# A change to a kernel

A Trainium2 kernel in Tile for eight cores. Each change is traced through the code before it is run; then its result is given, and at the end why.

## The inputs

From the reference program:

~~~python
kernel_name = 'mk_adaln_d1_jaxref_r8_32c2e7'
~~~

The reference program's inputs, by name, type and shape, before any split over the cores:

~~~text
L0_attn_hidden_states: bfloat16 [2, 1024, 256]
L0_attn_c_attn_w: bfloat16 [256, 768]
L0_attn_c_attn_b: bfloat16 [768]
L0_attn_c_proj_w: bfloat16 [256, 256]
L0_attn_c_proj_b: bfloat16 [256]
L0_attn_cam_gate: bfloat16 [128]
L0_attn_cam_w0: bfloat16 [1]
L0_attn_cam_w1: bfloat16 [1]
L0_ffn_proj1: bfloat16 [1024, 256]
L0_ffn_proj1_bias: bfloat16 [1024]
L0_ffn_proj2: bfloat16 [256, 1024]
L0_ffn_proj2_bias: bfloat16 [256]
L0_ffn_gate_w: bfloat16 [256, 8]
L0_c: bfloat16 [2, 256]
L0_wmod: bfloat16 [256, 1536]
~~~

## The kernel

This version passes the check below.

~~~python
import concourse.bass as bass
from concourse import mybir
from concourse.masks import make_identity
BF = mybir.dt.bfloat16
F32 = mybir.dt.float32
HF = mybir.dt.float16
ALU = mybir.AluOpType
ACT = mybir.ActivationFunctionType
AX = mybir.AxisListType
ENG = mybir.EngineType
P = 128
EPS = 1e-5
SCALE = 0.25
def input_shard_spec():
    return {"L0_attn_hidden_states": ("core_a", None, None), "L0_c": ("core_a", None)}
class Op:
    def __init__(self, name, engs, reads, writes, fn):
        self.name, self.engs, self.reads, self.writes, self.fn = name, engs, reads.split(), writes.split(), fn
def program(K):
    ops = []
    ps = K.psum = {}
    G = K.G = {}
    def op(name, engs, reads, writes, fn):
        ops.append(Op(name, engs, reads, writes, fn))
    def bank(name, shape, dt=F32):
        ps[name] = (shape, dt)
    def B(name):
        return K.bank(name)
    def copy(e, out, in_):
        if e == "A":
            K.s.copy(out=out, in_=in_)
        else:
            K.e(e).tensor_copy(out=out, in_=in_)
    def scl(e, out, in_, col):
        if e == "A":
            K.s.activation(out, in_, ACT.Copy, scale=col)
        elif e == "V":
            K.v.tensor_scalar(out, in_, col, None, ALU.mult)
        else:
            K.g.tensor_scalar(out, in_, col, 0.0, ALU.mult, ALU.add)
    def diag(name, out, row, col, reads, writes):
        op(name, {"G": 0.339, "V": 0.13}, reads, writes, lambda e: scl(e, out(), row(), col()))
    op("ec", {"A": 0.095}, "D:c TE", "ec", lambda e: K.s.activation(K.ec[:], K.cT[:], ACT.Exp, scale=-1.0))
    op("ec1", {"V": 0.07}, "ec", "ec1", lambda e: K.v.tensor_scalar(K.ec[:], K.ec[:], 1.0, None, ALU.add))
    op("ec2", {"V": 0.081}, "ec1", "ec2", lambda e: K.v.reciprocal(K.ec[:], K.ec[:]))
    op("sc", {"V": 0.071}, "ec2", "sc", lambda e: K.v.tensor_tensor(K.sc[:], K.cT[:], K.ec[:], ALU.mult))
    def cols_mm(psn, o, lhs, off, n, rhs):
        for j in range(n):
            for k in range(2):
                K.t.matmul(B(psn)[:, o + j : o + j + 1], lhsT=lhs[:, k, off + j * P : off + (j + 1) * P], rhs=rhs[:, k : k + 1], start=(k == 0), stop=(k == 1))
    bank("pca", [P, 2])
    bank("psa", [P, 2])
    bank("psB", [P, 10])
    bank("qb", [P, 2])
    op("pca", {"T": 0.09}, "sc D:ca", "pca", lambda e: cols_mm("pca", 0, K.wm, 256, 2, K.sc))
    op("ca1", {"V": 0.067}, "pca", "ca1", lambda e: K.v.tensor_scalar(K.ca1[:], B("pca")[:], 1.0, None, ALU.add))
    op("csA", {"V": 0.07}, "ca1", "csA", lambda e: K.v.tensor_scalar(K.csA[:], K.ca1[:], SCALE, None, ALU.mult))
    op("psa", {"T": 0.09}, "sc D:sa", "psa", lambda e: cols_mm("psa", 0, K.wm, 0, 2, K.sc))
    op("saB", {"V": 0.067}, "psa", "saB", lambda e: K.v.tensor_copy(out=K.saB[:], in_=B("psa")[:]))
    for k in range(4):
        for i in range(2):
            n = 2 * k + i
            op(f"bn{n}", {"V": 0.335}, f"D:x{k}", f"st{n}", lambda e, n=n: K.v.bn_stats(out=K.st[:, n, :], in_=K.xs[:, n, :]))
            op(f"ag{n}", {"V": 0.075}, f"st{n}", f"mv{n}", lambda e, n=n: K.v.bn_aggr(out=K.mv[:, n, :], in_=K.st[:, n, :]))
        kk = slice(2 * k, 2 * k + 2)
        op(f"ln{k}", {"A": 0.188}, f"mv{2*k} mv{2*k+1} TL", f"lr{k}", lambda e, kk=kk: K.s.activation(K.rs[:, kk], K.mv[:, kk, 1], ACT.Ln, bias=K.epst[:]))
        op(f"ex{k}", {"A": 0.095}, f"lr{k} TE", f"rs{k}", lambda e, kk=kk: K.s.activation(K.rs[:, kk], K.rs[:, kk], ACT.Exp, scale=-0.5))
        if k:
            op(f"nm{k}", {"V": 0.071}, f"rs{k}", f"nmr{k}", lambda e, kk=kk: K.v.scalar_tensor_tensor(K.nmr[:, kk], K.mv[:, kk, 0], -1.0, K.rs[:, kk], ALU.mult, ALU.mult))
        for i in range(2):
            n = 2 * k + i
            def norm(e, n=n, k=k):
                if k == 0:
                    K.v.tensor_scalar(K.xn[:, n, :], K.xs[:, n, :], K.mv[:, n, 0:1], K.rs[:, n : n + 1], ALU.subtract, ALU.mult)
                elif e == "A":
                    K.s.activation(K.xn[:, n, :], K.xs[:, n, :], ACT.Identity, scale=K.rs[:, n : n + 1], bias=K.nmr[:, n : n + 1])
                else:
                    K.e(e).tensor_scalar(K.xn[:, n, :], K.xs[:, n, :], K.rs[:, n : n + 1], K.nmr[:, n : n + 1], ALU.mult, ALU.add)
            op(f"nr{n}", {"V": 0.256} if k == 0 else {"V": 0.256, "G": 0.527, "A": 0.36}, f"rs{k}" if k == 0 else f"nmr{k}", f"xn{n}", norm)
        bank(f"xp{k}", [P, 2, 2, P], HF)
        for i in range(2):
            def tp(e, k=k, i=i):
                for ee in range(2):
                    K.t.transpose(B(f"xp{k}")[:, ee, i, :], K.xn[:, 2 * k + i, ee * P : (ee + 1) * P], K.identh[:])
            op(f"tp{2*k+i}", {"T": 0.14}, f"xn{2*k+i}", f"xp{k}", tp)
        op(f"xe{k}", {"A": 0.478, "V": 0.36}, f"xp{k}", f"xT{k}", lambda e, k=k: copy(e, K.xnT[:, :, k * 256 : (k + 1) * 256], B(f"xp{k}")[:].rearrange("p e a b -> p e (a b)")))
    op("tab1", {"A": 1.283}, "", "TL TT", lambda e: K.s.preload_act_table_set("exp_and_others"))
    for ee in range(2):
        op(f"wq{ee}", {"G": 0.445, "A": 0.4, "V": 0.256}, "ca1 D:Wq", f"Wq{ee}", lambda e, ee=ee: scl(e, K.Wq[:, ee, :], K.W[:, ee, 0:256], K.ca1[:, ee : ee + 1]))
    bank("wkp", [P, 2, 2, P], BF)
    def wkt(e):
        for k in range(2):
            for ee in range(2):
                K.t.transpose(B("wkp")[:, k, ee, :], K.W[:, ee, 256 + k * P : 256 + (k + 1) * P], K.ident[:])
    op("wkt", {"T": 0.27}, "D:Wk", "wkp", wkt)
    op("wke", {"A": 0.478, "V": 0.36}, "wkp", "WkT", lambda e: copy(e, K.WkT[:], B("wkp")[:]))
    op("qb", {"T": 0.09}, "saB D:Wq", "qb", lambda e: cols_mm("qb", 0, K.W, 0, 2, K.saB))
    op("bq", {"V": 0.071}, "qb D:ab", "bq", lambda e: K.v.tensor_tensor(K.bq[:], B("qb")[:], K.abT[:, 0:2], ALU.add))
    for k in range(2):
        bank(f"qp{k}", [P, 256])
        def qt(e, k=k):
            for ee in range(2):
                K.t.matmul(B(f"qp{k}")[:], lhsT=K.Wq[:, ee, k * P : (k + 1) * P], rhs=K.xnT[:, ee, 0:256], start=(ee == 0), stop=(ee == 1))
        def qe(e, k=k):
            if e == "A":
                K.s.activation(K.QT[:, k, :], B(f"qp{k}")[:], ACT.Identity, bias=K.bq[:, k : k + 1])
            else:
                K.v.tensor_scalar(K.QT[:, k, :], B(f"qp{k}")[:], K.bq[:, k : k + 1], None, ALU.add)
        op(f"qt{k}", {"T": 0.26}, "Wq0 Wq1 xT0" + (" mx100" if k else ""), f"qp{k}", qt)
        op(f"qe{k}", {"A": 0.358, "V": 0.392}, f"qp{k} bq", f"QT{k}", qe)
        if k == 0:
            for ee in range(2):
                bank(f"gp{ee}", [P, 256])
                op(f"gp{ee}", {"T": 0.131}, "WkT QT0", f"gp{ee}", lambda e, ee=ee: K.t.matmul(B(f"gp{ee}")[:], lhsT=K.WkT[:, 0, ee, :], rhs=K.QT[:, 0, :], start=True, stop=True))
                op(f"ge{ee}", {"A": 0.358, "V": 0.392}, f"gp{ee} csA", f"G1{ee}", lambda e, ee=ee: scl(e, K.G1[:, ee, :], B(f"gp{ee}")[:], K.csA[:, ee : ee + 1]))
            score_ops("1", op, bank, K, B)
    def psB(e):
        cols_mm("psB", 0, K.wm, 512, 2, K.sc)
        cols_mm("psB", 4, K.wm, 768, 4, K.sc)
        cols_mm("psB", 2, K.wm, 1280, 2, K.sc)
        cols_mm("psB", 8, K.W, 512, 2, K.saB)
    op("psB", {"T": 0.49}, "sc saB D:wmB D:Wv", "psB", psB)
    op("gab", {"V": 0.073}, "psB", "gab", lambda e: K.v.tensor_copy(out=K.gab[:], in_=B("psB")[:, 0:8]))
    op("cv", {"V": 0.071}, "psB D:ab", "cv", lambda e: K.v.tensor_tensor(K.cv[:], B("psB")[:, 8:10], K.abT[:, 4:6], ALU.add))
    sm = {"G": 0.199, "V": 0.073}
    op("sg1", sm, "gab", "sg1", lambda e: K.e(e).tensor_scalar(K.sg[:], K.gab[:], 0.0, 2.0, ALU.is_ge, ALU.mult))
    op("sg2", sm, "sg1", "sg2", lambda e: K.e(e).tensor_scalar(K.sg[:], K.sg[:], -1.0, 0.0, ALU.add, ALU.add))
    op("ga1", sm, "sg2 gab", "ga1", lambda e: K.e(e).tensor_tensor(K.gabs[:], K.gab[:], K.sg[:], ALU.mult))
    op("ga2", {"V": 0.077}, "ga1", "gabs", lambda e: K.v.scalar_tensor_tensor(K.gabs[:], K.gabs[:], 0.25, K.sg[:], ALU.max, ALU.mult))
    for n in range(4):
        diag(f"gad{n}", lambda n=n: K.gad[:, n, :], lambda: K.ident[:], lambda n=n: K.gabs[:, n : n + 1], "gabs", f"gad{n}")
    for n in range(2):
        diag(f"cvb{n}", lambda n=n: K.cvb[:, n, :], lambda: K.ones[:], lambda n=n: K.cv[:, n : n + 1], "cv", f"cvb{n}")
    op("b2g", {"G": 0.146, "V": 0.071}, "gabs D:b2", "b2g", lambda e: K.e(e).tensor_tensor(K.b2g[:], K.b2T[:], K.gabs[:, 2:4], ALU.mult))
    for n in range(2):
        diag(f"b2d{n}", lambda n=n: K.b2d[:, n, :], lambda: K.ident[:], lambda n=n: K.b2g[:, n : n + 1], "b2g", f"b2d{n}")
    for n in range(2):
        op(f"wvc{n}", {"G": 0.339, "V": 0.13, "A": 0.25}, "ca1 D:Wv", f"WvC{n}", lambda e, n=n: scl(e, K.WvC[:, n, :], K.W[:, n, 512:640], K.ca1[:, n : n + 1]))
    op("gatef", {"G": 0.124, "V": 0.069}, "D:gate", "gatef", lambda e: K.e(e).tensor_copy(out=K.gatef[:], in_=K.gateT[:]))
    op("gcv", {"G": 0.144, "V": 0.069}, "cv gatef", "gcv", lambda e: K.e(e).tensor_tensor(K.gcv[:], K.cv[:, 0:1], K.gatef[:], ALU.mult))
    op("lw1", {"G": 0.151, "V": 0.07}, "D:w01", "lw1", lambda e: K.e(e).tensor_scalar(K.lw[:], K.w01[:, 1:2], 0.5, 0.0, ALU.mult, ALU.add))
    op("lw2", {"G": 0.142, "V": 0.07}, "lw1", "lw2", lambda e: K.e(e).tensor_tensor(K.lw[:], K.lw[:], K.w01[:, 0:1], ALU.add))
    op("lw3", {"A": 0.094}, "lw2 TE", "lw3", lambda e: K.s.activation(K.lw[:], K.lw[:], ACT.Exp, scale=-1.0))
    op("lw4", {"V": 0.07}, "lw3", "lw4", lambda e: K.v.tensor_scalar(K.lw[:], K.lw[:], 1.0, None, ALU.add))
    op("lw5", {"V": 0.075}, "lw4", "lw", lambda e: K.v.reciprocal(K.lw[:], K.lw[:]))
    op("wkl", {"V": 0.196, "G": 0.6}, "lw WkT", "WkTl", lambda e: scl(e, K.WkTl[:], K.WkT[:, 0], K.lw[:]))
    op("mB1", {"V": 0.07, "G": 0.15}, "gab", "mB1", lambda e: K.e(e).tensor_copy(out=K.mB[:, 0:2], in_=K.gab[:, 4:6]))
    op("mB2", {"V": 0.07, "G": 0.2}, "gab", "mB2", lambda e: K.e(e).tensor_scalar(K.mB[:, 2:4], K.gab[:, 6:8], 1.0, 0.0, ALU.add, ALU.add))
    op("rebase", {"G": 0.3}, "D:W2r", "every", lambda e: K.g.memset(K.every[:, :, :, 0:1], 0.0))
    soft_ops("1", op, bank, K, B, copy)
    for h in range(2):
        bank(f"v1{h}", [P, 4, P])
        def v1(e, h=h):
            for tt in range(4):
                for ee in range(2):
                    K.t.matmul(B(f"v1{h}")[:, tt, :], lhsT=K.xnT[:, ee, (4 * h + tt) * P : (4 * h + tt + 1) * P], rhs=K.WvC[:, ee, :], start=(ee == 0), stop=(ee == 1))
        op(f"v1{h}", {"T": 0.526}, f"xT{2*h} xT{2*h+1} WvC0 WvC1", f"v1{h}", v1)
        op(f"v1e{h}", {"A": 0.478, "V": 0.598}, f"v1{h}", f"V1{h}", lambda e, h=h: copy(e, K.V1[:, 4 * h : 4 * h + 4, 0:P], B(f"v1{h}")[:]))
    for j in range(2):
        bank(f"cx1{j}", [P, 129])
        bank(f"zp{j}", [P, P], HF)
        for h in range(2):
            def cx(e, j=j, h=h):
                for tt in range(4 * h, 4 * h + 4):
                    K.t.matmul(B(f"cx1{j}")[:], lhsT=K.PT["1", j][:, tt, :], rhs=K.V1[:, tt, 0:129], start=(tt == 0), stop=(tt == 7))
            op(f"cx1{j}{h}", {"T": 0.266}, f"PT1{j}{h} V1{h}", f"cx1{j}", cx)
        op(f"r1{j}", {"V": 0.071}, f"cx1{j}", f"r1{j}", lambda e, j=j: K.v.reciprocal(K.rr["1", j][:], B(f"cx1{j}")[:, 128:129]))
        op(f"z{j}", {"V": 0.258, "A": 0.25}, f"r1{j} cx1{j}", f"z{j}", lambda e, j=j: scl(e, K.z[j][:], B(f"cx1{j}")[:, 0:128], K.rr["1", j][:]))
        op(f"zp{j}", {"T": 0.066}, f"z{j}", f"zp{j}", lambda e, j=j: K.t.transpose(B(f"zp{j}")[:], K.z[j][:], K.identh[:]))
        op(f"th{j}", {"A": 0.344}, f"zp{j} gcv gatef TT", f"TT{j}", lambda e, j=j: K.s.activation(K.TT[j][:], B(f"zp{j}")[:], ACT.Tanh, bias=K.gcv[:], scale=K.gatef[:]))
    bank("wps", [P, 2, 256])
    bank("gaP", [P, 256])
    bank("gbP", [P, 256])
    bank("crp", [P, 256])
    def wps(e):
        for ee in range(2):
            for k in range(2):
                K.t.matmul(B("wps")[:, ee, :], lhsT=K.WvT[:, k, ee * P : (ee + 1) * P], rhs=K.Wp[:, k, :], start=(k == 0), stop=(k == 1))
    op("gaP", {"T": 0.131}, "gad0 gad1", "gaP", lambda e: K.t.matmul(B("gaP")[:], lhsT=K.ones[:], rhs=K.gad[:, 0:2, :], start=True, stop=True))
    op("gae", {"A": 0.264, "V": 0.3}, "gaP", "gaB", lambda e: copy(e, K.gaB[:, 0:256], B("gaP")[:]))
    op("wps", {"T": 0.526}, "D:WvT D:Wp gaB", "wps", wps)
    for ee in range(2):
        op(f"wvp{ee}", {"V": 0.396}, "wps gaB ca1", f"Wvp{ee}", lambda e, ee=ee: K.v.scalar_tensor_tensor(K.Wvp[:, ee, :], B("wps")[:, ee, :], K.ca1[:, ee : ee + 1], K.gaB[:, 0:256], ALU.mult, ALU.mult))
    for q in range(4):
        bank(f"v2{q}", [P, 2, 256])
        def v2(e, q=q):
            for i in range(2):
                for ee in range(2):
                    K.t.matmul(B(f"v2{q}")[:, i, :], lhsT=K.xnT[:, ee, (2 * q + i) * P : (2 * q + i + 1) * P], rhs=K.Wvp[:, ee, :], start=(ee == 0), stop=(ee == 1))
        op(f"v2{q}", {"T": 0.526}, f"Wvp0 Wvp1 xT{q}", f"v2{q}", v2)
        op(f"v2e{q}", {"A": 0.478, "V": 0.598}, f"v2{q}", f"V2{q}", lambda e, q=q: copy(e, K.V2[:, 2 * q : 2 * q + 2, 0:256], B(f"v2{q}")[:]))
    op("gbP", {"T": 0.131}, "gad2 gad3", "gbP", lambda e: K.t.matmul(B("gbP")[:], lhsT=K.ones[:], rhs=K.gad[:, 2:4, :], start=True, stop=True))
    op("gbe", {"A": 0.264, "V": 0.3}, "gbP", "gbB", lambda e: copy(e, K.gaB[:, 256:512], B("gbP")[:]))
    for n in range(4):
        op(f"w2{n}", {"G": 1.04, "V": 0.56}, "D:W2r gbB", f"W2T{n}", lambda e, n=n: K.e(e).tensor_tensor(K.W2T[:, 2 * n : 2 * n + 2, :], K.W2r[:, 2 * n : 2 * n + 2, :], K.gaB[:, 256:512].unsqueeze(1).to_broadcast([P, 2, 256]), ALU.mult))
    def crp(e):
        for k in range(2):
            K.t.matmul(B("crp")[:], lhsT=K.cvb[:, k, :], rhs=K.Wp[:, k, :], start=(k == 0), stop=False)
        K.t.matmul(B("crp")[:], lhsT=K.ones[0:1, :], rhs=K.rows[0:1, 1024:1280], start=False, stop=True)
    op("crp", {"T": 0.5}, "cvb0 cvb1 D:Wp D:pb", "crp", crp)
    op("crs", {"A": 0.264, "V": 0.3}, "crp", "crS", lambda e: copy(e, K.crow[:], B("crp")[:]))
    op("crow", {"G": 0.681, "V": 0.33}, "crS gaB", "crow", lambda e: K.e(e).tensor_tensor(K.crow[:], K.crow[:], K.gaB[:, 0:256], ALU.mult))
    for j in range(2):
        op(f"xr{j}", {"G": 0.623, "V": 0.33}, "crow", f"xres{j}", lambda e, j=j: K.e(e).tensor_tensor(K.xres[:, j, :], K.xs[:, j, :], K.crow[:], ALU.add))
    for j in range(2):
        js = slice(j * P, (j + 1) * P)
        for ee in range(2):
            bank(f"pg{j}{ee}", [P, P])
            def base(e, j=j, ee=ee, js=js):
                for k in range(2):
                    K.t.matmul(B(f"pg{j}{ee}")[:], lhsT=K.WkT[:, k, ee, :], rhs=K.QT[:, k, js], start=(k == 0), stop=False)
            op(f"pb{j}{ee}", {"T": 0.131}, f"WkT QT0 QT1 z{j}", f"pg{j}{ee}", base)
            op(f"pe{j}{ee}", {"T": 0.066}, f"WkTl TT{j}", f"pg{j}{ee}", lambda e, j=j, ee=ee: K.t.matmul(B(f"pg{j}{ee}")[:], lhsT=K.WkTl[:, ee, :], rhs=K.TT[j][:], start=False, stop=True))
            op(f"g2{j}{ee}", {"V": 0.258, "A": 0.251}, f"pg{j}{ee} csA", f"G2{j}{ee}", lambda e, j=j, ee=ee, js=js: scl(e, K.G2[:, ee, js], B(f"pg{j}{ee}")[:], K.csA[:, ee : ee + 1]))
    score_ops("2", op, bank, K, B)
    soft_ops("2", op, bank, K, B, copy)
    op("tab2", {"A": 1.283}, "", "TT TE TG", lambda e: K.s.preload_act_table_set("gelu_and_others"))
    for j in range(2):
        bank(f"cx2{j}", [P, 257])
        for h in range(2):
            def cx2(e, j=j, h=h):
                for tt in range(4 * h, 4 * h + 4):
                    K.t.matmul(B(f"cx2{j}")[:], lhsT=K.PT["2", j][:, tt, :], rhs=K.V2[:, tt, 0:257], start=(tt == 0), stop=(tt == 7))
            op(f"cx2{j}{h}", {"T": 0.53}, f"PT2{j}{h} V2{2*h} V2{2*h+1}", f"cx2{j}", cx2)
        op(f"r2{j}", {"V": 0.071}, f"cx2{j}", f"r2{j}", lambda e, j=j: K.v.reciprocal(K.rr["2", j][:], B(f"cx2{j}")[:, 256:257]))
        op(f"x1{j}", {"V": 0.396}, f"r2{j} cx2{j} xres{j}", f"x1{j}", lambda e, j=j: K.v.scalar_tensor_tensor(K.x1[j][:], B(f"cx2{j}")[:, 0:256], K.rr["2", j][:], K.xres[:, j, :], ALU.mult, ALU.add))
        op(f"bnF{j}", {"V": 0.335}, f"x1{j}", f"stF{j}", lambda e, j=j: K.v.bn_stats(out=K.stF[j][:], in_=K.x1[j][:]))
        op(f"agF{j}", {"V": 0.075}, f"stF{j}", f"mvF{j}", lambda e, j=j: K.v.bn_aggr(out=K.mvF[j][:], in_=K.stF[j][:]))
        op(f"ve{j}", {"V": 0.069}, f"mvF{j}", f"ve{j}", lambda e, j=j: K.v.tensor_scalar(K.ve[j][:], K.mvF[j][:, 1:2], EPS, None, ALU.add))
        op(f"pw{j}", {"G": 0.505}, f"ve{j}", f"rsF{j}", lambda e, j=j: K.g.tensor_tensor(K.rsF[j][:], K.ve[j][:], K.mhalf[:], ALU.pow))
        op(f"h2{j}", {"V": 0.323}, f"rsF{j} x1{j}", f"h2{j}", lambda e, j=j: K.v.tensor_scalar(K.h2[j][:], K.x1[j][:], K.mvF[j][:, 0:1], K.rsF[j][:], ALU.subtract, ALU.mult))
        for ee in range(2):
            bank(f"hp{j}{ee}", [P, P], HF)
            op(f"hp{j}{ee}", {"T": 0.066}, f"h2{j}", f"hp{j}{ee}", lambda e, j=j, ee=ee: K.t.transpose(B(f"hp{j}{ee}")[:], K.h2[j][:, ee * P : (ee + 1) * P], K.identh[:]))
            def ht(e, j=j, ee=ee):
                sc_, bi = K.mB[:, 2 + ee : 3 + ee], K.mB[:, ee : ee + 1]
                if e == "A":
                    K.s.activation(K.h2T[j][:, ee, :], B(f"hp{j}{ee}")[:], ACT.Identity, scale=sc_, bias=bi)
                else:
                    K.v.tensor_scalar(K.h2T[j][:, ee, :], B(f"hp{j}{ee}")[:], sc_, bi, ALU.mult, ALU.add)
            op(f"ht{j}{ee}", {"V": 0.252, "A": 0.344}, f"hp{j}{ee} mB1 mB2", f"h2T{j}{ee}", ht)
        bank(f"pf{j}", [P, 256])
        for hh in range(2):
            bank(f"fp{j}{hh}", [P, 4, P])
            def bias1(e, j=j, hh=hh):
                for h in range(4):
                    ht_ = 4 * hh + h
                    K.t.matmul(B(f"fp{j}{hh}")[:, h, :], lhsT=K.rows[0:1, ht_ * P : (ht_ + 1) * P], rhs=K.ones[0:1, :], start=(h == 0), stop=False, skip_group_check=True)
            def ffn1(e, j=j, hh=hh):
                for h in range(4):
                    ht_ = 4 * hh + h
                    for ee in range(2):
                        K.t.matmul(B(f"fp{j}{hh}")[:, h, :], lhsT=K.W1T[:, ee, ht_ * P : (ht_ + 1) * P], rhs=K.h2T[j][:, ee, :], start=False, stop=(ee == 1), skip_group_check=True)
            op(f"b1{j}{hh}", {"T": 0.3}, f"D:b1 x1{j}", f"fp{j}{hh}", bias1)
            op(f"f1{j}{hh}", {"T": 0.526}, f"h2T{j}0 h2T{j}1 D:W1T", f"fp{j}{hh}", ffn1)
            op(f"gl{j}{hh}", {"A": 0.478}, f"fp{j}{hh} TG", f"gT{j}{hh}", lambda e, j=j, hh=hh: K.s.activation(K.gT[j][:, 4 * hh : 4 * hh + 4, :], B(f"fp{j}{hh}")[:], ACT.Gelu))
        op(f"b2{j}", {"T": 0.131}, f"b2d0 b2d1 h2{j}", f"pf{j}", lambda e, j=j: K.t.matmul(B(f"pf{j}")[:], lhsT=K.ones[:], rhs=K.b2d[:], start=True, stop=False))
        for hh in range(2):
            def ffn2(e, j=j, hh=hh):
                for h in range(4 * hh, 4 * hh + 4):
                    K.t.matmul(B(f"pf{j}")[:], lhsT=K.gT[j][:, h, :], rhs=K.W2T[:, h, :], start=False, stop=(h == 7))
            op(f"f2{j}{hh}", {"T": 0.526}, f"gT{j}{hh} W2T{2*hh} W2T{2*hh+1}", f"pf{j}", ffn2)
        op(f"fin{j}", {"V": 0.335}, f"pf{j} x1{j}", f"mine{j}", lambda e, j=j: K.v.tensor_tensor(K.mine[:, j, :], B(f"pf{j}")[:], K.x1[j][:], ALU.add))
    return ops
def score_ops(p, op, bank, K, B):
    for j in range(2):
        for h in range(2):
            bank(f"s{p}{j}{h}", [P, 512])
            def score(e, j=j, h=h):
                Gt = K.G1 if p == "1" else K.G2
                for ee in range(2):
                    K.t.matmul(B(f"s{p}{j}{h}")[:], lhsT=Gt[:, ee, j * P : (j + 1) * P], rhs=K.xnT[:, ee, h * 512 : (h + 1) * 512], start=(ee == 0), stop=(ee == 1))
            g = "G10 G11" if p == "1" else f"G2{j}0 G2{j}1"
            op(f"s{p}{j}{h}", {"T": 0.526}, f"{g} xT{2*h} xT{2*h+1}", f"s{p}{j}{h}", score)
            op(f"mx{p}{j}{h}", {"V": 0.598}, f"s{p}{j}{h}", f"mx{p}{j}{h}", lambda e, j=j, h=h: K.v.reduce_max(out=K.mx[p, j][:, h : h + 1], in_=B(f"s{p}{j}{h}")[:], axis=AX.X))
        op(f"nx{p}{j}", {"V": 0.071}, f"mx{p}{j}0 mx{p}{j}1", f"nx{p}{j}", lambda e, j=j: K.v.tensor_reduce(out=K.nx[p, j][:], in_=K.mx[p, j][:], axis=AX.X, op=ALU.max, negate=True))
def soft_ops(p, op, bank, K, B, copy):
    for j in range(2):
        for h in range(2):
            op(f"e{p}{j}{h}", {"A": 0.571}, f"s{p}{j}{h} nx{p}{j} TE", f"P{p}{j}{h}", lambda e, j=j, h=h: K.s.activation(K.Pn[p, j][:, 4 * h : 4 * h + 4, :], B(f"s{p}{j}{h}")[:].rearrange("p (a b) -> p a b", a=4), ACT.Exp, bias=K.nx[p, j][:]))
            bank(f"pp{p}{j}{h}", [P, 4, P], HF)
            def tr(e, j=j, h=h):
                for tt in range(4):
                    K.t.transpose(B(f"pp{p}{j}{h}")[:, tt, :], K.Pn[p, j][:, 4 * h + tt, :], K.identh[:])
            op(f"pt{p}{j}{h}", {"T": 0.266}, f"P{p}{j}{h}", f"pp{p}{j}{h}", tr)
            op(f"pe{p}{j}{h}x", {"V": 0.331, "A": 0.478}, f"pp{p}{j}{h}", f"PT{p}{j}{h}", lambda e, j=j, h=h: copy(e, K.PT[p, j][:, 4 * h : 4 * h + 4, :], B(f"pp{p}{j}{h}")[:]))
ORDER = """
warm:512 warm:512 warm:512 warm:512 warm:512 ec:A ec1:V warm:512 ec2:V sc:V warm:512 bn0:V warm:512 bn1:V pca:T warm:512 ag0:V warm:512 ag1:V ca1:V
bn2:V ln0:A wq1:G bn3:V wkt:T ex0:A wq0:G nr0:V psa:T wke:A ag3:V nr1:V tp0:T bn5:V tp1:T warm:512 bn4:V xe0:A warm:512 ag5:V ag4:V ag2:V bn7:V ln1:A
qt0:T ln2:A csA:V bn6:V warm:512 ex1:A ex2:A nm1:V warm:512 ag6:V nm2:V nr2:A nr3:G saB:V ag7:V wvc0:V qb:T wvc1:V ln3:A nr5:G tp2:T bq:V ex3:A tp3:T
qe0:A nm3:V psB:T nr4:G nr6:V xe1:A gp0:T gp1:T nr7:A gab:V lw1:G tp6:T ge0:V tp4:T lw2:G ge1:A tp5:T gatef:G tp7:T cv:V sg1:V v10:T xe2:A cvb0:V
sg2:G xe3:V ga1:G tab1:A s110:T cvb1:V gcv:G ga2:V mB1:V gad2:V gad1:G s111:T gad3:V mx110:V gad0:G s101:T b2g:G lw3:A mx111:V v1e0:A s100:T lw4:V
nx11:V v11:T mx101:V e110:A gaP:T mx100:V crp:T e111:A pt110:T gae:V v1e1:A pt111:T nx10:V pe110x:V wps:T e100:A pe111x:V rebase:G cx110:T lw5:V
e101:A b2d1:V wvp1:V wkl:G pt100:T cx111:T wvp0:V pe100x:A pt101:T r11:V b2d0:V qt1:T crs:A z1:V cx100:T pe101x:V qe1:A zp1:T v20:T crow:V th1:A mB2:V
cx101:T xr1:V xr0:G v2e0:A pb10:T pe10:T pb11:T r10:V pe11:T z0:V v21:T g210:A g211:V zp0:T pb00:T s210:T th0:A v2e1:A s211:T mx210:V pe00:T pb01:T
pe01:T v23:T g200:A mx211:V g201:A v22:T v2e3:A nx21:V s200:T e210:A v2e2:V s201:T e211:A mx200:V pt210:T gbP:T mx201:V pt211:T pe210x:A warm:512
pe211x:V gbe:A cx210:T nx20:V w21:V w20:G e200:A cx211:T w23:V e201:A pt200:T w22:G r21:V x11:V pe200x:A pt201:T bnF1:V b110:T pe201x:A cx200:T agF1:V
tab2:A ve1:V pw1:G cx201:T b111:T h21:V r20:V hp11:T x10:V hp10:T b21:T ht11:A ht10:V b100:T bnF0:V f110:T agF0:V ve0:V f111:T pw0:G gl10:A b101:T
gl11:A h20:V f210:T hp01:T hp00:T f211:T ht01:A ht00:V b20:T f100:T fin1:V f101:T gl00:A gl01:A f200:T f201:T fin0:V
"""
BANK = dict(kv.split("=") for kv in """
pca=6 wkp=6 psa=5 xp0=4 qp0=4 qb=5 xp1=6 psB=5 gp0=4 gp1=3 xp3=2 xp2=6 v10=1 s110=3 s111=2 s101=6 s100=5 v11=1 gaP=4 crp=0 pp110=3 pp111=2
wps=4 cx11=3 pp100=5 pp101=6 qp1=2 cx10=5 zp1=3 v20=0 pg10=3 pg11=2 v21=6 zp0=3 pg00=5 s210=2 s211=0 pg01=6 v23=3 v22=5 s200=6 s201=3
pp210=5 gbP=2 pp211=0 cx21=5 pp200=6 pp201=3 fp10=5 cx20=6 fp11=3 hp11=0 hp10=2 pf1=4 fp00=6 fp01=2 hp01=3 hp00=5 pf0=0
""".split())
FIRST = (1, 0)
class Ctx:
    pass
def kernel(tc, ins, outs):
    nc = tc.nc
    x = ins["L0_attn_hidden_states"][0]
    c = ins["L0_c"]
    aw, ab = ins["L0_attn_c_attn_w"], ins["L0_attn_c_attn_b"]
    pw, pb = ins["L0_attn_c_proj_w"], ins["L0_attn_c_proj_b"]
    gate = ins["L0_attn_cam_gate"]
    w0, w1 = ins["L0_attn_cam_w0"], ins["L0_attn_cam_w1"]
    p1, b1 = ins["L0_ffn_proj1"], ins["L0_ffn_proj1_bias"]
    p2, b2 = ins["L0_ffn_proj2"], ins["L0_ffn_proj2_bias"]
    wmod = ins["L0_wmod"]
    out = outs[0]
    v, s, t, g, sp = nc.vector, nc.scalar, nc.tensor, nc.gpsimd, nc.sync
    K = Ctx()
    K.v, K.s, K.t, K.g = v, s, t, g
    engs = {"V": v, "A": s, "T": t, "G": g}
    K.e = engs.__getitem__
    with tc.sbuf_pool(name="sb", bufs=1) as sb, tc.psum_pool(name="pp", bufs=1) as pp:
        uid = [0]
        def T(shape, dt=BF, name="t"):
            uid[0] += 1
            return sb.tile(shape, dt, name=f"{name}_{uid[0]}")
        live = {}
        def bank(name):
            if name not in live:
                shape, dt = K.psum[name]
                live[name] = pp.tile(shape, dt, tag=f"b{BANK[name]}", bufs=1, name=f"ps_{name}")
            return live[name]
        K.bank = bank
        K.mine = T([P, 2, 256], BF, "mine")
        K.every = T([P, 2, 8, 256], BF, "every")
        with tc.manual_schedule(engines={ENG.PE, ENG.DVE, ENG.Activation, ENG.Pool, ENG.SP}):
            dum = T([P, 512], BF, "dum")
            v.memset(dum[:], 0.0)
            K.ident = T([P, P], BF, "ident")
            make_identity(nc, K.ident[:])
            K.ones = T([P, P], BF, "ones")
            v.memset(K.ones[:], 1.0)
            K.rows = T([1, 1280], BF, "rows")
            K.mhalf = T([P, 1], F32, "mhalf")
            v.memset(K.mhalf[:], -0.5)
            K.epst = T([P, 1], F32, "epst")
            v.memset(K.epst[:], EPS)
            K.V1 = T([P, 8, 130], HF, "V1")
            v.memset(K.V1[:, :, 128:129], 1.0)
            K.V2 = T([P, 8, 258], HF, "V2")
            v.memset(K.V2[:, :, 256:257], 1.0)
            K.identh = T([P, P], HF, "identh")
            v.tensor_copy(out=K.identh[:], in_=K.ident[:])
            for nm, shape, dt in (
                ("xs", [P, 8, 256], BF), ("W", [P, 2, 768], BF), ("Wp", [P, 2, 256], BF), ("wm", [P, 2, 1536], BF),
                ("WvT", [P, 2, 256], BF), ("W1T", [P, 2, 1024], BF), ("W2r", [P, 8, 256], BF), ("w01", [P, 2], BF),
                ("cT", [P, 2], BF), ("abT", [P, 6], BF), ("gateT", [P, 1], BF), ("b2T", [P, 2], BF),
                ("ec", [P, 2], F32), ("sc", [P, 2], BF), ("ca1", [P, 2], F32), ("csA", [P, 2], F32), ("saB", [P, 2], BF),
                ("st", [P, 8, 6], F32), ("mv", [P, 8, 2], F32), ("rs", [P, 8], F32), ("nmr", [P, 8], F32),
                ("xn", [P, 8, 256], HF), ("xnT", [P, 2, 1024], HF), ("Wq", [P, 2, 256], HF), ("WkT", [P, 2, 2, P], HF),
                ("bq", [P, 2], F32), ("QT", [P, 2, 256], HF), ("G1", [P, 2, 256], HF), ("G2", [P, 2, 256], HF),
                ("gab", [P, 8], F32), ("cv", [P, 2], F32), ("sg", [P, 8], F32), ("gabs", [P, 8], F32),
                ("gad", [P, 4, P], HF), ("cvb", [P, 2, P], HF), ("b2g", [P, 2], F32), ("b2d", [P, 2, P], HF),
                ("WvC", [P, 2, P], HF), ("gatef", [P, 1], F32), ("gcv", [P, 1], F32), ("lw", [P, 1], F32),
                ("WkTl", [P, 2, P], HF), ("mB", [P, 4], F32), ("gaB", [P, 512], F32), ("Wvp", [P, 2, 256], HF),
                ("W2T", [P, 8, 256], HF), ("crow", [P, 256], F32), ("xres", [P, 2, 256], F32),
            ):
                setattr(K, nm, T(shape, dt, nm))
            K.z = [T([P, P], HF, "z") for _ in range(2)]
            K.TT = [T([P, P], HF, "TT") for _ in range(2)]
            K.x1 = [T([P, 256], F32, "x1") for _ in range(2)]
            K.h2 = [T([P, 256], HF, "h2") for _ in range(2)]
            K.h2T = [T([P, 2, P], HF, "h2T") for _ in range(2)]
            K.gT = [T([P, 8, P], HF, "gT") for _ in range(2)]
            K.stF = [T([P, 6], F32, "stF") for _ in range(2)]
            K.mvF = [T([P, 2], F32, "mvF") for _ in range(2)]
            K.ve = [T([P, 1], F32, "ve") for _ in range(2)]
            K.rsF = [T([P, 1], F32, "rsF") for _ in range(2)]
            both = [(p, j) for p in "12" for j in range(2)]
            K.mx = {pj: T([P, 2], F32, "mx") for pj in both}
            K.nx = {pj: T([P, 1], F32, "nx") for pj in both}
            K.rr = {pj: T([P, 1], F32, "rr") for pj in both}
            K.Pn = {pj: T([P, 8, P], HF, "Pn") for pj in both}
            K.PT = {pj: T([P, 8, P], HF, "PT") for pj in both}
            wmr = wmod.rearrange("(k p) j -> p k j", p=P)
            awr = aw.rearrange("(k p) j -> p k j", p=P)
            def cols(eng, dst, src, pat="(k p) -> p k"):
                eng.dma_start(out=dst[:], in_=src.rearrange(pat, p=P), allow_slow_non_contiguous=True)
            s.preload_act_table_set("natural_log_exp_and_others")
            cols(s, K.cT, c[:], "o (k p) -> p (o k)")
            s.dma_start(out=K.W[:, :, 0:256], in_=awr[:, :, 0:256])
            g.dma_start(out=K.rows[0:1, 1024:1280], in_=pb[:].unsqueeze(0))
            g.dma_start(out=K.rows[0:1, 0:1024], in_=b1[:].unsqueeze(0))
            pid_s = sp.partition_id()
            def load_x(k):
                off = ((pid_s + k) % 4) * 256
                sp.dma_start(
                    out=K.xs[:, 2 * k : 2 * k + 2, :],
                    in_=x[bass.ds(off, 256), :].rearrange("(n p) e -> p n e", p=P),
                )
            load_x(0)
            sp.dma_start(out=K.wm[:, :, 256:512], in_=wmr[:, :, 256:512])
            load_x(1)
            sp.dma_start(out=K.W[:, :, 256:512], in_=awr[:, :, 256:512])
            sp.dma_start(out=K.wm[:, :, 0:256], in_=wmr[:, :, 0:256])
            load_x(2)
            load_x(3)
            cols(sp, K.abT, ab[:])
            sp.dma_start(out=K.W[:, :, 512:768], in_=awr[:, :, 512:768])
            sp.dma_start(out=K.wm[:, :, 512:1536], in_=wmr[:, :, 512:1536])
            sp.dma_start(out=K.Wp[:], in_=pw.rearrange("(k p) j -> p k j", p=P))
            cols(sp, K.gateT, gate[:])
            cols(sp, K.b2T, b2[:])
            sp.dma_start(out=K.w01[:, 0:1], in_=w0[:].partition_broadcast(P))
            sp.dma_start(out=K.w01[:, 1:2], in_=w1[:].partition_broadcast(P))
            sp.dma_start_transpose(out=K.WvT[:], in_=aw[:, 512:768])
            sp.dma_start_transpose(out=K.W1T[:], in_=p1[:, :])
            sp.dma_start_transpose(out=K.W2r[:], in_=p2[:, :])
            dm = pp.tile([P, 512], F32, tag="b7", bufs=1, name="ps_warm")
            ops = {o.name: o for o in program(K)}
            for item in ORDER.split():
                name, e = item.split(":")
                if name == "warm":
                    n = int(e)
                    t.matmul(dm[:, 0:n], lhsT=dum[:, 0:P], rhs=dum[:, 0:n], start=True, stop=True)
                else:
                    ops[name].fn(e)
        outv = out.rearrange("b (q j p) e -> p j (b q) e", q=4, j=2)
        with tc.collective(replica_groups=[list(range(8))], shared_outs=[K.every[:]], sems=2) as cc:
            for j in FIRST:
                cc.remote_dma_broadcast_einops(K.every[:, j], K.mine[:, j], remote_sem=cc.sems[j], repeat="R p f -> S p R f")
            for j in FIRST:
                cc.wait_inc(cc.sems[j], 16, acquire=[K.every[:, j]])
        for j in FIRST:
            sp.dma_start(out=outv[:, j], in_=K.every[:, j])
~~~

## The check

Each version is built for the chip and then run in the instruction-level simulator with its race detector on. The run must end, and the outputs must be finite and agree with the reference within bounds. A version can fail by a data race, a semaphore race, a deadlock, NaN or inf, wrong values, a read of memory that it has not written, or a refusal by the build. The simulator fills memory that was never written with NaN and refuses most reads of bytes that still belong to an earlier tile. Tile gives a tile its slot at its first write; tiles of one tag take their slots in the order in which the code first writes them, while other ready work may be reordered; a deadlock over slots is found when the kernel is built.

## Change 1, to the kernel above

~~~diff
--- before.py
+++ after.py
@@ -1,5 +1,6 @@
 import concourse.bass as bass
 from concourse import mybir
+from concourse.libnrt import PhysicalAddress, get_dma_mask_from_physical, logical_to_physical_core_id
 from concourse.masks import make_identity
 BF = mybir.dt.bfloat16
 F32 = mybir.dt.float32
@@ -431,9 +432,14 @@
                     ops[name].fn(e)
         outv = out.rearrange("b (q j p) e -> p j (b q) e", q=4, j=2)
         with tc.collective(replica_groups=[list(range(8))], shared_outs=[K.every[:]], sems=2) as cc:
-            for j in FIRST:
-                cc.remote_dma_broadcast_einops(K.every[:, j], K.mine[:, j], remote_sem=cc.sems[j], repeat="R p f -> S p R f")
-            for j in FIRST:
-                cc.wait_inc(cc.sems[j], 16, acquire=[K.every[:, j]])
+            for arm in tc.SwitchCoreId([ENG.Pool]):
+                me = arm.logical % 8
+                root = logical_to_physical_core_id(arm.logical - me, arm.node_id_4, trn_type="TRN2")
+                pa = PhysicalAddress.from_phys(root, node_id=arm.node_id_4)
+                mask = get_dma_mask_from_physical(int(arm) % 128, root)
+                for n, j in enumerate(FIRST):
+                    cc.remote_dma(K.every[:, j, me], K.mine[:, j], remote_sem=cc.sems[n], pid=pa.pnc, routing_id=pa.rid, dma_engine_mask=mask)
+                    if me == 0:
+                        cc.wait_inc(cc.sems[n], 96, acquire=[K.every[:, j]])
         for j in FIRST:
             sp.dma_start(out=outv[:, j], in_=K.every[:, j])
~~~

### Trace

1. The diff, hunk by hunk.
   - Import hunk: adds `PhysicalAddress`, `get_dma_mask_from_physical` and `logical_to_physical_core_id`. It touches no buffer.
   - Collective hunk, removed: the loop with `remote_dma_broadcast_einops` on `K.every[:, j]` and `cc.sems[j]`, and the loop with `wait_inc(cc.sems[j], 16, acquire=[K.every[:, j]])`.
   - Collective hunk, added: a Pool switch with one arm per core. Each arm sends `K.mine[:, j]` into `K.every[:, j, me]` of one core named by `root`, on `cc.sems[n]`. Under `if me == 0:` it waits for 96 with `acquire=[K.every[:, j]]`.
   - Unchanged and after it: `sp.dma_start(out=outv[:, j], in_=K.every[:, j])` on every core.
   - PSUM banks, pool tags and tile shapes are unchanged.

2. Names and indices. `me = arm.logical % 8` and the group is `list(range(8))`, so logical 0 gives me 0, logical 3 gives me 3 and logical 7 gives me 7. `arm.logical - me` is logical 0 in each case. `root` is therefore the physical number of the group's first core. `PhysicalAddress` and the mask function are both imported before use. The helper signatures are not printed, so their argument order cannot be checked here.

3. Operand shapes. `K.mine` is [128, 2, 256] BF and `K.mine[:, j]` is [128, 256]. `K.every` is [128, 2, 8, 256] and `K.every[:, j, me]` is [128, 256] BF. Dtypes match, the last dim is contiguous with 512 bytes per partition, and both sides are in SBUF, which a DMA may reach. Shape and memory are legal.

4. Is the slot for each rank the right one? The removed pattern `"R p f -> S p R f"` put rank R's tile in slot R. The new line puts it in slot `me`, which is the same number. `outv` is `"b (q j p) e -> p j (b q) e"`, so slot 3 is b=0, q=3 and slot 7 is b=1, q=3. On the root the eight slots land in the same rows as before. This closes for the root.

5. Semaphore choice. `FIRST = (1, 0)`, so n=0 pairs with j=1 and n=1 with j=0. Sender and waiter both use `cc.sems[n]` in the same iteration. `sems=2` covers n=0 and n=1. Each semaphore serves one half only, so increments from different halves do not mix.

6. Does the wait inside the loop lock up the root? Root's Pool stream is: send j=1, wait sems[0], send j=0, wait sems[1]. Cores 1 to 7 send j=1, then j=0, with no wait between. Root's own contribution to sems[0] is issued before its wait on sems[0]. Its contribution to sems[1] is issued after sems[0] is met, which needs nothing from sems[1]. The order of the halves is the same on every core, so no cycle forms.

7. Does 96 fit? The old count was 16, from eight senders that each broadcast to eight destinations, so two increments per sender per destination. That fits sixteen engines shared over eight destinations. The new sends go to one destination with an engine mask.
   - With 16 engines from each sender, the sum would be 128, and 96 could be met before all data had landed. The Trainium skill's DMA page warns that only the full count means that all data landed.
   - With 16 engines from four cores of one die and 8 from the other four, the sum is 64 + 32 = 96. With 12 from each sender it is also 96.
   - The mask is a function of source and root, so a count that differs by route is natural. The body of `get_dma_mask_from_physical` is not printed. This stays open, without a finding.

8. Readers of `K.mine`. `fin1:V` writes `K.mine[:, 1]` and `fin0:V` writes `K.mine[:, 0]`, each once, from `pf` plus `x1`. Both come before the collective in traced order, and the send names `K.mine[:, j]` as its source, so the half has a producer on every core. Half 1 is sent first, as its producer finishes first. Closed.

9. Writers of `K.every` on the root. `rebase:G` memsets through `K.g`, since its lambda calls `K.g.memset(K.every[:, :, :, 0:1], 0.0)`; it zeroes the first element of each of the 16 rows of 256. The remote sends then write all 256 elements of slots 0 to 7 for both halves. The wait with `acquire=[K.every[:, j]]` precedes the SP read of the same half. If 96 is the full count, the root reads complete data.

10. Who writes `K.every` on cores 1 to 7? In the old code the broadcast carried every rank R to every core S, so each core held all eight slots. In the new code each send's `pid=pa.pnc, routing_id=pa.rid` come from `root` alone.
    - Arm me=0 sends to the root, which is itself.
    - Arm me=3 sends to the root.
    - Arm me=7 sends to the root.
    No line sends to cores 1 to 7, and not even their own slot is copied locally. The only local write is the memset of element 0 of each row.

11. What do cores 1 to 7 do next? The wait is guarded by `if me == 0:`, but the final loop is not. Core 3 runs `sp.dma_start(out=outv[:, 1], in_=K.every[:, 1])` and then half 0. Per partition and half it reads 8 x 256 = 2048 elements, of which 8 were written by the memset and 2040 were written by nothing. The stated fill of never-written memory is NaN, so seven of the eight cores store NaN into `out`.

12. Could those bytes still belong to an earlier tile instead? `K.every` is allocated from `sb` with its own name and `bufs=1`, next to `K.mine`, and no printed tile shares its slot. The read is of never-written bytes, so it yields NaN rather than a refusal over ownership.

13. Could the NaN on cores 1 to 7 go unnoticed? Only if the check took the output of the root alone. The printed check says that the outputs must be finite, and no printed line limits it to one core. `input_shard_spec` names inputs only. A root-only gather does look designed for such a case, which leaves some chance of a pass.

14. Weighing. Slots, shapes, semaphore pairing and progress all close. The count of 96 is plausible but rests on an unseen mask; if it were short, the root could read early. The stronger fault is step 11: on every schedule seven cores copy unfilled `K.every` into `out`, with no later line to overwrite it. The forecast is NaN in an output, with a pass left possible if only the first core's output is compared.

Verdict before the run: it produces NaN or inf (chance of passing: 36 in 100).

### Result

The version read memory that it had not written, or went out of bounds.

~~~text
concourse.bass_interp.WorkerFailure: Worker process crashed during simulation: 8 (exit code 1)
Worker 8 raised RuntimeError: Attempt to read data for sbuf tensor every_2_101 (id: 7) accessed memory that's partially uninitialized
~~~

## Trying a fix

Step 11 found this fault. `every_2_101` is `K.every`, read by the unguarded `sp.dma_start` loop; 8 is the worker, whose position in the group the message leaves out, likely a non-root. The store needs the root guard that the wait already has.

~~~diff
--- before.py
+++ after.py
@@ -442,4 +442,6 @@
                     if me == 0:
                         cc.wait_inc(cc.sems[n], 96, acquire=[K.every[:, j]])
-        for j in FIRST:
-            sp.dma_start(out=outv[:, j], in_=K.every[:, j])
+        for arm in tc.SwitchCoreId([ENG.SP]):
+            if arm.logical % 8 == 0:
+                for j in FIRST:
+                    sp.dma_start(out=outv[:, j], in_=K.every[:, j])
~~~

Only the root, which receives all eight slots, now reads `K.every`; the acquire still orders that read behind the count of 96. Two risks remain. The other cores leave `out` unwritten, which fails if every core's output is compared. The count itself rests on an unprinted mask. The root-only gather makes a comparison of the first core's output somewhat more likely than not. Chance of passing: 57 in 100.

The patched version passed the check.

The run confirms that the read was the fault and that the check accepts 96 and seven cores that store nothing; the patched version was not run on a chip. The patch cures the fault: the unfilled read is gone and the root-only gather stays. It gives up `out` on the seven other cores, which the kernel before the change filled.

## Why change 1 failed

The deciding rule is printed in the check, which lists "a read of memory that it has not written" as a failure. Before the change the broadcast filled all eight slots on every core, and `acquire=[K.every[:, j]]` held each core's store until they had landed.

On a chip the seven cores of the failing version would store leftover SBUF bytes into their `out`; whether anyone uses those copies is not settled by the code.

The trace in hindsight. The cause was right, but the failure's form was wrong: the forecast named NaN in an output, and the result is a refused read. Step 10 decided it, with the right counts in step 11 (8 written, 2040 not). Step 11's "seven of the eight cores store NaN into `out`" is false, and so is step 14's "seven cores copy unfilled `K.every` into `out`" for this run: the simulator stopped at the read. Step 12's "yields NaN rather than a refusal over ownership" is false in its NaN half: the refusal came for unwritten bytes, while no ownership by an earlier tile was involved. Step 13's "Only if the check took the output of the root alone" is false, and so is the pass that step 14 leaves possible on that ground: the check fails a read of unwritten memory by itself, whichever outputs are compared. Step 6 treats the waits as Pool waits ("Root's Pool stream is: send j=1, wait sems[0]"); by default `wait_inc` executes nothing, so the right stream is two sends, and no lock-up still holds. Step 7 left 96 open on an unseen mask; the patched version keeps 96 and passes.

To carry over. When an all-to-all broadcast becomes a gather to one core, check every unguarded read of the shared buffer on the other cores and count which elements something still writes there, locally or from a peer; a partial memset leaves the rest uninitialized.
